# A change to a kernel

A Trainium2 kernel in raw Bass. Each change is traced through the code before it is run; then its result is given, and at the end why.

## The inputs

From the reference program:

~~~python
kernel_name = 'mk_early_fusion_d1_tok_img768_r4_2a2ab4'
~~~

The reference program's inputs, by name, type and shape:

~~~text
x: float32 [32, 3, 96, 96]
txt: float32 [32, 128, 192]
L0_tok_ln1_g: float32 [768]
L0_tok_ln1_b: float32 [768]
L0_tok_W_lin: float32 [768, 192]
L0_tok_b_lin: float32 [192]
L0_tok_ln2_g: float32 [192]
L0_tok_ln2_b: float32 [192]
L0_tok_pos_embedding: float32 [1, 37, 192]
L0_tok_cls_token: float32 [1, 1, 192]
L0_attn_Wq: float32 [192, 192]
L0_attn_bq: float32 [192]
L0_attn_Wk: float32 [192, 192]
L0_attn_bk: float32 [192]
L0_attn_Wv: float32 [192, 192]
L0_attn_bv: float32 [192]
L0_ffn_ln1_g: float32 [192]
L0_ffn_ln1_b: float32 [192]
L0_ffn_in_w: float32 [576, 192]
L0_ffn_in_b: float32 [576]
L0_ffn_out_w: float32 [192, 192]
L0_ffn_out_b: float32 [192]
L0_ffn_mlp_w1: float32 [192, 768]
L0_ffn_mlp_b1: float32 [768]
L0_ffn_mlp_w2: float32 [768, 192]
L0_ffn_mlp_b2: float32 [192]
L0_ffn_ln2_g: float32 [192]
L0_ffn_ln2_b: float32 [192]
L0_ffn_gate_w: float32 [4, 192]
L0_ffn_gate_b: float32 [4]
L0_ffn_exp_w1: float32 [4, 192, 768]
L0_ffn_exp_b1: float32 [4, 768]
L0_ffn_exp_w2: float32 [4, 768, 192]
L0_ffn_exp_b2: float32 [4, 192]
~~~

## The kernel

This version passes the check below. Parts that the changes do not touch are left out, as marked.

~~~python
from contextlib import ExitStack
import numpy as np
import concourse.bass as bass
from concourse import mybir
F32 = mybir.dt.float32
F32R = mybir.dt.float32r
ALU = mybir.AluOpType
ACT = mybir.ActivationFunctionType
AX_X = mybir.AxisListType.X
I32 = mybir.dt.int32
P = 128
B = 32
# ... lines 13 to 15 left out
S = NIMG + NTXT
SE = S + S % 2
D = 192
DA = D + 1
PD = 768
HID = 768
# ... lines 22 to 25 left out
PAIRS = B // 2
KP = PD // P
KH = HID // P
KD = (128, 64)
KA = (128, 65)
EPS = 1e-5
TB = 120
TG = 4
GT = TB * TG
GROUPS = B * S // GT
# ... lines 36 to 43 left out
FULL = (ROWS * TOPK) // GT
HALVES = NE - 1
TILES = FULL + HALVES
# ... lines 47 to 50 left out
BLOCKS = LIST_ROWS // GT
FILL = 3
assert BLOCKS % FILL == 0 and BLOCKS // FILL == PAIRS - 1
FILLED = 16 * (BLOCKS + 1)
# ... lines 55 to 85 left out
        self.sem, self.eng, self.base, self.k = sem, eng, 0, 0
# ... lines 87 to 95 left out
def build_program(nc, a, out):
    ctx = ExitStack()
    def sem(name):
        return ctx.enter_context(nc.semaphore(name))
    def sb(stack, name, shape, dt=F32):
        return stack.enter_context(nc.sbuf_tensor(name, shape, dt))
# ... lines 102 to 106 left out
    PS = ctx.enter_context(nc.psum_tensor("PS", [P, 8, 512], F32))
# ... lines 108 to 111 left out
    b1c = sb(ctx, "b1c", [P, NF, KH])
    g2c = sb(ctx, "g2c", [P, 2])
    b2c = sb(ctx, "b2c", [P, 2])
    gwf = sb(ctx, "gwf", [P, 2, NE])
    gbb = sb(ctx, "gbb", [P, NE])
    token_id = sb(ctx, "token_id", [TB, GROUPS, TG], I32)
    one = ExitStack()
# ... lines 119 to 160 left out
    setup = ExitStack()
# ... lines 162 to 166 left out
    setup.close()
    runs = {}
    for tensor, cols in ((setup_consts, SETUP_COLS), (consts, CONST_COLS)):
        at = 0
# ... lines 171 to 197 left out
    XNTS = (XNT, XNTB)
    sb(one, "gap", [P, 4310 - 2 * PD - KP * P - (1 + PTILES) * D - 9 * PTILES])
    rw1 = sb(one, "rw1", [P, NF, 2, HID])
    rw2 = sb(one, "rw2", [P, NF, KH, D])
    rb2 = sb(one, "rb2", [1, D])
    one.close()
    two = ctx
    w1r = sb(two, "w1r", [P, 3, 4, HID], F32R)
    stage = ExitStack()
    w1s = sb(stage, "w1s", [P, 2, 4, HID], F32R)
    stage.close()
# ... lines 209 to 213 left out
    w2r = sb(two, "w2r", [P, NF, KH, 2 * D], F32R)
    b2r = sb(two, "b2r", [P, D], F32R)
# ... lines 216 to 218 left out
    earlier = sb(two, "earlier", [TB, TB], F32R)
# ... lines 220 to 241 left out
    tile_i = sb(two, "tile_i", [TB, TILES])
    tile_rows = sb(two, "tile_rows", [TB, TILES])
# ... lines 244 to 247 left out
    ntile = sb(two, "ntile", [TB, NE])
    ahead = sb(two, "ahead", [TB, LISTS])
    jump = sb(two, "jump", [TB, LISTS])
    full = sb(two, "full", [TB, NE])
    taken = sb(two, "taken", [TB, NE])
    left = sb(two, "left", [TB, LISTS])
    lists_at = sb(two, "lists_at", [TB, (LATE + HALVES) * LISTS])
    of_list = sb(two, "of_list", [TB, LATE + HALVES, LISTS])
    tile_expert = sb(two, "tile_expert", [TB, TILES])
    tile_start = sb(two, "tile_start", [TB, TILES])
    one_hot = sb(two, "one_hot", [TB, TILES, NE])
    plan = sb(two, "plan", [TB, 2, TILES], I32)
    cs4 = sb(two, "cs4", [TB, TG, NE])
    cs = sb(two, "cs", [TB, TILES, TG])
    ids = sb(two, "ids", [TB, TILES, TG], I32)
# ... lines 263 to 268 stand in the diff
    sb(two, "spare_two", [P, 2 * TG * D - TG * RC - 480 - (3 * NE * NE + 4 * NE + 2 * HALVES + 1 + 2 * (LATE + HALVES) * LISTS
                                                           - NE * NE - TILES * (2 * NE - 1) - 12)])
    X = sb(two, "X", [TB, XBUF, TG, D])
    GF = sb(two, "GF", [P, 3, GT])
    GH0 = sb(two, "GH0", [P, KH, GT], F32R)
    GL0 = sb(two, "GL0", [P, KH, GT], F32R)
    R1 = sb(two, "R1", [TB, TG, RC])
    R2 = sb(two, "R2", [TB, TG, RC])
    R = (R0, R1, R2)
    GH1 = sb(two, "GH1", [P, KH, GT], F32R)
    GL1 = sb(two, "GL1", [P, KH, GT], F32R)
    XT = sb(two, "XT", [P, 2, GT], F32R)
    GH, GL = (GH0, GH1), (GL0, GL1)
    setup_in = sem("setup_in")
    const_in = sem("const_in")
# ... lines 284 to 313 left out
    pool_step = sem("pool_step")
# ... lines 315 to 331 left out
    h1_stored = sem("h1_stored")
# ... lines 333 to 367 left out
    filled = sem("filled")
# ... lines 369 to 371 left out
    actT_ready = sem("actT_ready")
    zfT_ps = sem("zfT_ps")
    zf_ready = sem("zf_ready")
# ... lines 375 to 382 left out
    up_ps = sem("up_ps")
    gelu_ready = sem("gelu_ready")
    high_ready = sem("high_ready")
    hid_ready = sem("hid_ready")
    down_ps = sem("down_ps")
    down_read = sem("down_read")
    var2_ready = sem("var2_ready")
    rstd2_ready = sem("rstd2_ready")
    z2_ready = sem("z2_ready")
    base_stored = [sem(f"base_stored{b}") for b in range(XBUF)]
    plan_ready = sem("plan_ready")
    rows_in = [sem("rows_in0"), sem("rows_in1")]
    w1_stored = sem("w1_stored")
    w1_in = [sem("w1_in0"), sem("w1_in1")]
    meta_ready = sem("meta_ready")
# ... lines 398 to 403 stand in the diff
    def patch_bank(t):
        return 0 if t == 6 else 4
    def token_bank(t):
        return {PTILES - 2: 1, PTILES - 1: 5}.get(t, 2 + t % 2)
    def copies_up_to(g, on_act):
        return sum((k in ON_ACT) == on_act for k in range(g + 1))
    def probT_views(g):
        u, c = g // 3, g % 3
        t, r = TILE_OF[u // 2], u % 2
        src = PS[:, 4 + g % 2, 0:3 * P]
        dst = PT[:, 3 * r + c, :, :]
        if t < 2:
# ... lines 416 to 421 stand in the diff
        return 4 if n < GROUPS - 2 else 7
    def xbuf(i):
        return (i + 1) % 2
    block = ctx.enter_context(nc.Block())
    NVEC = 13
    def bc(ap, n):
        return ap.rearrange("(o d) -> o d", o=1).to_broadcast([n, ap.shape[-1]])
    @block.sync
    def _(sp):
        def load_patches(t):
            if t >= PBUF:
                sp.wait_ge(xnT_ps, t - PBUF + 1)
            sp.dma_start(XPS[t % PBUF][:, :], a["patches"][P * t:P * t + P, :]).then_inc(patches_in[t % PBUF], 16)
        def load_text(i):
            sp.dma_start(H[:, 0:2, :], a["txt"][bass.ds(2 * i, 2)].rearrange("b p d -> p b d")).then_inc(txt_in, 16)
# ... lines 437 to 458 left out
        for k in range(2):
            sp.dma_start(ow[64 * k:P, k, :], a["out_wT"][P * k:P * k + KD[k], :]).then_inc(ow_in, 16)
# ... lines 461 to 468 left out
        def h1_store(i, more):
            sp.wait_ge(h1_ready, i + 1)
            store_tile(i, H1, h1_out, h1_stored)
# ... lines 472 to 485 left out
        def load_raw(f):
            s = raw_in[f]
            w1 = a["mlp_w1"] if f == 0 else a["exp_w1"][f - 1]
            w2 = a["mlp_w2"] if f == 0 else a["exp_w2"][f - 1]
            sp.dma_start(rw1[:, f, 0, :], w1[0:P, :]).then_inc(s, 16)
            for r in range(2):
                sp.dma_start(rw1[64 * r:64 * r + 64, f, 1, :], w1[P:D, :]).then_inc(s, 16)
            sp.dma_start(rw2[:, f, :, :], w2.rearrange("(k p) d -> p k d", p=P)).then_inc(s, 16)
# ... lines 494 to 500 left out
        vec(gwf[:, 0, :], a["gate_wT"][0:P, :])
        for r in range(2):
            vec(gwf[64 * r:64 * r + 64, 1, :], a["gate_wT"][P:D, :])
# ... lines 504 to 510 left out
        def fill(n):
            for k in range(FILL):
                to = listd[bass.ds(n * FILL * GT + k * GT, GT), :].rearrange("(a p) c -> p a c", p=TB)
                sp.dma_start(to, empty[:, :, :]).then_inc(filled, 16)
        sp.wait_ge(empty_ready, 3)
        sp.dma_start(out[ROWS:ROWS + GT, :].rearrange("(a p) d -> p a d", p=TB), empty[:, :, 0:D]).then_inc(filled, 16)
        fill(0)
        fill(PAIRS - 2)
        with sp.Fori(1, PAIRS - 3) as i:
# ... lines 520 to 522 left out
        x1_store(PAIRS - 4)
        h1_store(PAIRS - 2, True)
        fill(PAIRS - 3)
# ... lines 526 to 530 left out
        assert XBUF * GT <= (PAIRS - 3) * 2 * S
        sp.wait_ge(x1_stored, (PAIRS - 3) * 48 + 1)
        for n in range(XBUF):
            load_x(n)
        x1_store(PAIRS - 3)
        h1_store(PAIRS - 1, False)
        x1_store(PAIRS - 2)
        x1_store(PAIRS - 1)
        sp.wait_ge(x1_stored, PAIRS * 48 + 1)
# ... lines 540 to 562 left out
        sp.wait_ge(filled, FILLED)
# ... lines 564 to 568 left out
        for i in range(2, TILES):
# ... lines 570 to 574 left out
            sp.wait_ge(up_ps, (GROUPS + i - 1) * KH)
# ... lines 576 to 579 left out
        for w in range(2):
            sp.wait_ge(added[w], 16 * adds_to(TILES - 1 - (TILES - 1 - w) % 2))
        assert nvec[0] == NVEC, nvec
    @block.gpsimd
    def _(pool):
# ... lines 585 to 610 left out
        nc.gpsimd.memset(eps_half[:, :], -0.5).then_inc(pool_step, 1)
        nc.gpsimd.memset(XA[:, :, D:DA], 1.0).then_inc(pool_step, 1)
        nc.gpsimd.iota(head_at[:, :], [[-HD, 4]], base=64, channel_multiplier=1).then_inc(pool_step, 1)
# ... lines 614 to 617 left out
        nc.gpsimd.memset(PX[:, :, :, S:NTXT + 64], 0.0).then_inc(pool_step, 1)
# ... lines 619 to 625 left out
        last.then_inc(pool_step, 1)
        pool.wait_ge(pool_step, 5)
# ... lines 628 to 688 left out
        rstd(1, 3)
        yrstd(8)
        patch_tokens(8)
        body(0, first=True)
        with pool.Fori(1, PAIRS - 1) as i:
            body(i)
        body(PAIRS - 1, lin=False)
        pool.wait_ge(x1_ready, PAIRS)
        nc.gpsimd.memset(euler[:, :, :], float(np.e)).then_inc(phase_done, 1)
        nc.gpsimd.memset(tri[:, :, :], 1.0).then_inc(pool_step, 1)
        pool.wait_ge(pool_step, 6)
        nc.gpsimd.affine_select(out=tri[:, :, :], in_=tri[:, :, :], compare_op=ALU.is_gt, fill=0.0, base=0,
                                pattern=[[1, LISTS], [-1, LISTS]], channel_multiplier=0).then_inc(pool_step, 1)
        nc.gpsimd.memset(earlier_f[:, :], 1.0).then_inc(pool_step, 1)
        pool.wait_ge(pool_step, 8)
# ... lines 704 to 711 stand in the diff
            nc.gpsimd.memset(expert_no[:, e:e + 1], float(e))
            nc.gpsimd.memset(expert_no[:, NE + e:NE + e + 1], float(NE + e))
        nc.gpsimd.memset(halved[:, :, 0:1], 0.0)
        nc.gpsimd.memset(halved[:, 0, 1:3], -1.0)
        nc.gpsimd.memset(halved[:, 1, 1:2], -float(GT // 2))
        nc.gpsimd.memset(halved[:, 1, 2:3], -float(GT))
        for k in range(TOPK):
            last = nc.gpsimd.memset(nth[:, k:k + 1], float(k))
        nc.gpsimd.iota(plan[:, 0, :], [[1, TILES]], base=0, channel_multiplier=0)
        nc.gpsimd.iota(plan[:, 1, :], [[GT, TILES]], base=0, channel_multiplier=0).then_inc(pool_step, 1)
        def rows_to_out(n):
            nc.gpsimd.dma_start(out[n * GT:n * GT + GT, :].rearrange("(a p) d -> p a d", p=TB), X[:, n % XBUF, :, :],
                                accum_op=ALU.add).then_inc(base_stored[n % XBUF], 16)
        def lexp(n):
            pool.wait_ge(ldiff_ready, n + 1)
# ... lines 727 to 750 left out
        pool.wait_ge(filled, FILLED)
        pool.wait_ge(h1_stored, PAIRS * 48 + 1)
# ... lines 753 to 775 left out
        for i in range(2, TILES):
            add_tile(i, TG * (i - 2))
    @block.scalar
    def _(act):
        def copy(dst, src, scale=1.0):
            return nc.scalar.activation(dst, src, ACT.Copy, scale=scale)
        def scores_of_tokens():
            act.wait_ge(setup_ps, 2)
            copy(AT[:, 0, :], PS[:, 0, 0:DA], float(D) ** -0.5)
            copy(AT[0:65, 1, :], PS[0:65, 0, DA:2 * DA], float(D) ** -0.5).then_inc(setup_act, 1)
        def value_bias_T():
            act.wait_ge(setup_ps, 4)
            copy(vbT[:, 0, :], PS[:, 0, 0:P])
            copy(vbT[:, 1, :], PS[:, 0, P:2 * P]).then_inc(setup_act, 1)
        def transposed(dst, bank, rows, ready):
            copy(dst[:, 0, :, :], PS[:, bank, 0:2 * D].rearrange("p (b c) -> p b c", b=2))
            copy(dst[0:rows, 1, :, :], PS[0:rows, bank + 1, 0:2 * D].rearrange("p (b c) -> p b c", b=2)).then_inc(ready, 1)
        def exps(i, u):
# ... lines 794 to 796 left out
            for c in range(3):
                for r in range(2):
                    to = r * (NTXT + 64)
                    last = nc.scalar.activation(PX[:, u % 2, c, to:to + S], PS[:, 2 * (u % 2) + r, c * S:(c + 1) * S], ACT.Exp,
                                                bias=nb[:, u, 3 * r + c:3 * r + c + 1], scale=-1.0)
            last.then_inc(prob_ready, 1)
        def probsT(i, *gs):
            for g in gs:
                act.wait_ge(probT_ps, i * 18 + g + 1)
                copy(*probT_views(g)).then_inc(probT_act_ready, 1)
        def bias_rows():
            act.wait_ge(setup_first_in, 16)
            copy(lnp_rep[:, :, :], lnp_b[:, :].unsqueeze(2).to_broadcast([P, KP, P]))
            copy(fb_rep[:, 0, :], fb[:, 0:1].to_broadcast([P, P]))
            copy(fb_rep[0:64, 1, :], fb[0:64, 1:2].to_broadcast([64, P])).then_inc(bias_rows_ready, 1)
        def patch_weights(ks):
            act.wait_ge(setup_first_in, 16)
            act.wait_ge(const_first_in, 16)
            for k in ks:
                last = copy(wpatch[:, k, :], wlin[:, k, :], lnp_g[:, k:k + 1])
            last.then_inc(wpatch_ready, 1)
        def weights_high():
            act.wait_ge(setup_in, 16)
            for k in range(2):
                for to, w in ((wqkr, wqk[:, k, :, :]), (wvr, wv[:, k, :])):
                    last = copy(to[:, 2 * k], w, fg[:, k:k + 1])
            last.then_inc(high_weights_ready, 1)
        def centred(t):
            act.wait_ge(mean_ready, t + 1)
            x = XPS[t % PBUF]
            nc.scalar.activation(x[:, :], x[:, :], ACT.Identity, bias=pneg[:, t:t + 1], scale=1.0).then_inc(xn_ready, 1)
        def ynormed(t):
# ... lines 829 to 831 left out
            nc.scalar.activation(YN[:, t % 3, :], YR[:, t % 3, :], ACT.Identity, bias=ynb[:, t:t + 1],
                                 scale=yrs[:, t:t + 1]).then_inc(ynorm_ready, 1)
        def xnT(t):
# ... lines 835 to 837 left out
            to, bank = XNTS[t % 2], patch_bank(t)
            copy(to[:, 0:4, :], PS[:, bank, :].rearrange("p (k c) -> p k c", k=4))
            copy(to[:, 4:6, :], PS[:, bank + 1, 0:2 * P].rearrange("p (k c) -> p k c", k=2)).then_inc(xnT_ready, 1)
# ... lines 841 to 843 left out
        def lin_y(j, m):
            act.wait_ge(lin_y_ps, j * 2 + m + 1)
            copy(YB[0:KA[m], m, :, :], PS[0:KA[m], 6 + m, 0:2 * S].rearrange("p (b q) -> p b q", b=2)).then_inc(lin_y_ready, 1)
        def lin_v(j):
            act.wait_ge(lin_v_ps, j + 1)
            copy(VL[:, 0:2, :], PS[:, 6, 0:2 * D].rearrange("p (b d) -> p b d", b=2))
            copy(VL[:, 2, :], PS[:, 7, 0:D]).then_inc(lin_v_ready, 1)
        def lin_m(j):
            act.wait_ge(lin_m_ps, j * 2 + 1)
            copy(MT[:, :, 0:S], PS[:, 6, 0:2 * S].rearrange("p (b q) -> p b q", b=2))
            act.wait_ge(lin_m_ps, j * 2 + 2)
            for b in range(2):
                own = slice(64 * b, 64 * b + NIMG)
                last = copy(MI[own, b, 0:S], PS[own, 7, 0:S])
            last.then_inc(lin_m_ready, 1)
        def zT(j):
            act.wait_ge(zT_ps, j + 1)
            copy(ZH[:, :], PS[:, 6, 0:2 * D])
            copy(ZS[0:64, :], PS[0:64, 7, 0:2 * D]).then_inc(zT_high, 1)
        def queries(j):
            for v, m in enumerate((0, 0, 2)):
                act.wait_ge(qk_ps, j * 4 + QK_ORDER.index(m) + 1)
                to = Q[:, v, :].rearrange("p (b q) -> p b q", b=2)[:, :, 0:S]
                nc.scalar.activation(to, PS[:, qk_bank(m), 0:2 * SE].rearrange("p (b q) -> p b q", b=2)[:, :, 0:S], ACT.Identity,
                                     bias=qb[:, v:v + 1], scale=own[:, v % 2:v % 2 + 1]).then_inc(q_ready, 1)
        def contextsT(i, b):
            act.wait_ge(ctxT_ps, i * 2 + b + 1)
            src = PS[:, 2 * b, 0:2 * D].rearrange("p (c q) -> p c q", c=2)
            copy(CT[:, 0:2, P * b:P * b + P], src[:, :, 0:P])
            copy(CT[:, 0:2, 2 * P + 64 * b:2 * P + 64 * b + NIMG], src[:, :, P:S]).then_inc(ctxT_ready, 1)
        def w1_high(f):
            if f == 1:
                act.wait_ge(h1_ready, PAIRS)
            if f == 0:
                act.wait_ge(v_ready, PAIRS)
                act.wait_ge(ub_ready, PAIRS)
            act.wait_ge(raw_in[f], 64)
            for k in range(2):
                last = copy(w1_parts(f)[:, 2 * k, :], rw1[:, f, k, :])
            last.then_inc(w1hi_ready, 1)
        def w2_high(f):
            copy(w2r[:, f, :, 0:D], rw2[:, f, :, :]).then_inc(w2hi_ready, 1)
# ... lines 886 to 959 left out
        centred(7)
        xnT(6)
        ynormed(5)
        xnT(7)
        centred(8)
        ynormed(6)
        zT(0)
        xnT(8)
        queries(0)
        ynormed(7)
        ynormed(8)
        body(0)
        with act.Fori(1, PAIRS - 1) as i:
            body(i)
        last_body(PAIRS - 1)
# ... lines 975 to 987 stand in the diff
            act.wait_ge(zfT_ps, n + 1)
            for k in range(2):
                last = scaled(k, ZF[0:KD[k], k, :])
            last.then_inc(zf_ready, 1)
        def row_high(i):
            at, n = xbuf(i), rows_of(i)
            act.wait_ge(actT_ps, GROUPS + i + 1)
            act.wait_ge(actT_ready, GROUPS + i)
            for k, high in ((0, XH[:, at, 0:n]), (1, XS[0:64, at, 0:n])):
# ... lines 997 to 1006 stand in the diff
                act.wait_ge(gelu_ready, n * KH + m + 1 + 2)
                copy(GH[0][:, m, :], GF[:, m % 3, :]).then_inc(high_ready, 1)
        def step(n, at):
            mlp_gelus(n, range(KH))
            if n + 1 < GROUPS:
                token_high(n + 1, 1 - at)
            else:
                row_high(0)
            if n > 0:
                gate_input(n - 1)
            if n == 0:
                w1_high(NF - 1)
                for f in range(1, NF):
                    w2_high(f)
        for n in range(GROUPS):
            step(n, n % 2)
        row_high(1)
        def turn(i):
            base = (GROUPS + i + 1) * KH
            if i == TILES - 2:
                row_high_out(i)
            if i + 1 in (0, EARLY):
                act.wait_ge(plan_ready, 1 if i < 0 else 2)
            e = act.value_load(plan[0:1, 0, i + 1:i + 2], min_val=0, max_val=NE - 1)
            for m in range(KH):
                gelu(base, m, b1c[:, bass.ds(e + 1, 1), m:m + 1].rearrange("p a b -> p (a b)"), rows_of(i + 1))
                if m % 2 == 0:
# ... lines 1034 to 1040 stand in the diff
            if 0 <= i < TILES - 2:
                row_high_out(i)
        def row_high_out(i):
            at, q = i % 2, i // 2
            act.wait_ge(meta_ready, i + 1)
            if q > 0:
                act.wait_ge(added[at], 16 * adds_to(i - 2))
            for t in range(parts_of(i)):
                act.wait_ge(down_ps, GROUPS * TG + parts_to(i) + t + 1)
                nc.scalar.activation(YO[:, at, t, :], PS[0:TB, 4 + t, 0:D], ACT.Copy, scale=cs[:, i, t:t + 1]).then_inc(high_out, 1)
        for i in range(-1, TILES - 1):
            turn(i)
        row_high_out(TILES - 1)
    @block.vector
    def _(dve):
        steps = Steps(dve_step, dve)
        tt, ts, cp = nc.vector.tensor_tensor, nc.vector.tensor_scalar, nc.vector.tensor_copy
        stt = nc.vector.scalar_tensor_tensor
        def own_masks():
            dve.wait_ge(pool_step, 5)
            steps.link(ts(head_at[:, :], head_at[:, :], 31, None, ALU.bitwise_and))
            steps.link(ts(own[:, :], head_at[:, :], HD, None, ALU.is_lt))
        def patch_weights(ks):
            dve.wait_ge(setup_first_in, 16)
            dve.wait_ge(const_first_in, 16)
            for k in ks:
                last = ts(wpatch[:, k, :], wlin[:, k, :], lnp_g[:, k:k + 1], None, ALU.mult)
# ... lines 1068 to 1076 left out
        def pair_biases():
# ... lines 1078 to 1081 left out
            ts(qb[:, 0:2], own[:, 0:2], qkb[:, 0:1], None, ALU.mult)
            ts(qb[:, 2:3], own[:, 0:1], qkb[:, 2:3], None, ALU.mult)
            nc.vector.memset(mx[:, 0, 0:1], 0.0).then_inc(h1_stored, 1)
# ... lines 1085 to 1094 left out
        def stats(j, k, src, n):
# ... lines 1096 to 1101 left out
            ts(ve[:, k - 1, 0:n], mv[:, k - 1, 0:n, 1], EPS, None, ALU.add).then_inc(var_ready[k], 1)
        def normed(j, k, src, dst, n):
            dve.wait_ge(rstd_ready[k], j + 1)
            for t in range(n):
                last = ts(dst(t), src(t), mv[:, k - 1, t, 0:1], rs[:, k - 1, t:t + 1], ALU.subtract, ALU.mult)
            return last
        def patch_stats(t):
# ... lines 1109 to 1113 left out
            ts(pneg[:, t:t + 1], pmv[:, t, 0:1], -1.0, None, ALU.mult).then_inc(mean_ready, 1)
            ts(pve[:, t:t + 1], pmv[:, t, 1:2], EPS, None, ALU.add).then_inc(pvar_ready, 1)
        def token_stats(t):
# ... lines 1117 to 1124 left out
            ts(yneg[:, t:t + 1], ymv[:, t, 0:1], -1.0, None, ALU.mult)
            ts(yve[:, t:t + 1], ymv[:, t, 1:2], EPS, None, ALU.add).then_inc(yvar_ready, 1)
# ... lines 1127 to 1136 left out
        def lin_out(j):
            dve.wait_ge(lin_ps, j + 1)
            dve.wait_ge(h1_stored, j * 48 + 1)
# ... lines 1140 to 1151 left out
            ts(ve[:, 4, :], mv[:, 3, :, 1], 1.0 + EPS, EPS * EPS, ALU.mult, ALU.add).then_inc(var_ready[5], 1)
            ts(ve[:, 3, :], mv[:, 3, :, 1], EPS, None, ALU.add).then_inc(var_ready[4], 1)
# ... lines 1154 to 1161 left out
        def z_out(j):
            dve.wait_ge(rstd_ready[5], j + 1)
            for t in range(3):
                last = ts(Z[:, t, :], H1[:, t, :], mv[:, 3, t, 0:1], rs[:, 4, t:t + 1], ALU.subtract, ALU.mult)
# ... lines 1166 to 1182 left out
        def keys(j, m):
            dve.wait_ge(qk_ps, j * 4 + QK_ORDER.index(m) + 1)
            for at, key, n in ((0, P, NIMG), (NIMG, 0, S)):
                cols = PS[:, qk_bank(m), 0:2 * SE].rearrange("p (b q) -> p b q", b=2)[:, :, key:key + n]
                last = ts(K[:, m // 2, :, at:at + n], cols, qkb[:, m:m + 1], -HEAD_SCALE, ALU.add, ALU.mult)
# ... lines 1188 to 1314 left out
        before = steps.base + steps.k
        N_STEPS = 7
        with dve.Fori(1, PAIRS - 2) as i:
# ... lines 1318 to 1320 left out
        steps.at(before + (PAIRS - 3) * N_STEPS)
        body(PAIRS - 2, more=False)
        last_body(PAIRS - 1)
        x1_out(PAIRS - 1)
        steps.at(steps.base + steps.k)
        def token_low(n, at):
            dve.wait_ge(actT_hi, n + 1)
            tt(XL[:, at, :], PS[:, 0, 0:GT], XH[:, at, :].bitcast(F32), ALU.subtract)
            tt(XS[64:P, at, :], PS[0:64, 1, 0:GT], XS[0:64, at, :].bitcast(F32), ALU.subtract).then_inc(actT_ready, 1)
        nc.vector.memset(mx[:, 0, 0:1], 0.0).then_inc(hid_ready, 3)
        nc.vector.memset(mx[:, 0, 1:2], 0.0).then_inc(gelu_ready, 2)
        nc.vector.memset(mx[:, 0, 2:3], 0.0).then_inc(down_read, 4)
        cp(pad[:, :], ident[:, 0:1]).then_inc(phase_done, 1)
        token_low(0, 0)
        dve.wait_ge(phase_done, 3)
        steps.link(nc.vector.memset(b2r[:, :].bitcast(F32), 0.0))
        dve.wait_ge(vec_in, NVEC * 16)
# ... lines 1338 to 1344 stand in the diff
        def row_low(i):
            at, n = xbuf(i), rows_of(i)
            dve.wait_ge(actT_hi, GROUPS + i + 1)
            tt(XL[:, at, 0:n], ZF[:, 0, 0:n], XH[:, at, 0:n].bitcast(F32), ALU.subtract)
            tt(XS[64:P, at, 0:n], ZF[0:64, 1, 0:n], XS[0:64, at, 0:n].bitcast(F32), ALU.subtract).then_inc(actT_ready, 1)
        def mlp_hidden(n, ms):
            for m in ms:
                dve.wait_ge(high_ready, n * KH + m + 1)
                tt(GL[0][:, m, :], GF[:, m % 3, :], GH[0][:, m, :].bitcast(F32), ALU.subtract).then_inc(hid_ready, 1)
        def row_hidden(i, at, ms):
            base, n = (GROUPS + i) * KH, rows_of(i)
            for m in ms:
                if m % 2 == 0:
                    dve.wait_ge(high_ready, GROUPS * KH + i * (KH // 2) + m // 2 + 1)
                else:
                    dve.wait_ge(gelu_ready, base + m + 1 + 2)
                    steps.link(cp(GH[at][:, m, 0:n], GF[:, m % 3, 0:n]))
                tt(GL[at][:, m, 0:n], GF[:, m % 3, 0:n], GH[at][:, m, 0:n].bitcast(F32), ALU.subtract).then_inc(hid_ready, 1)
        def mlp_sum(n):
            for t in range(TG):
                dve.wait_ge(down_ps, n * TG + t + 1)
            if n == 0:
                dve.wait_ge(x1_stored, PAIRS * 48 + 1)
                dve.wait_ge(h1_stored, PAIRS * 48 + 1)
# ... lines 1369 to 1372 left out
        def mlp_stats(n, ts):
            for t in ts:
                last = nc.vector.bn_stats(st2[:, t, :], X[:, n % XBUF, t, :])
            steps.link(last)
        def mlp_moments():
# ... lines 1378 to 1381 left out
            ts(ve2[:, :], mv2[:, :, 1], EPS, None, ALU.add).then_inc(var2_ready, 1)
        def x2_normed(n):
# ... lines 1384 to 1387 left out
            for t in range(TG):
                last = ts(to[:, t, 0:D], X[:, n % XBUF, t, :], mv2[:, t, 0:1], rs2[:, t:t + 1], ALU.subtract, ALU.mult)
            last.then_inc(z2_ready, 1)
            cp(to[:, :, D + NE].bitcast(I32), token_id[:, n, :])
        def routing(n):
# ... lines 1393 to 1405 left out
            ts(sel[:, :], rank[:, :, :].rearrange("p t e -> p (t e)"), float(TOPK), None, ALU.is_lt).then_inc(sel_ready, 1)
# ... lines 1407 to 1449 left out
        def start_of_tile(lo, n, lists, to):
# ... lines 1451 to 1456 left out
            steps.link(ts(plan[:, 1, lo:lo + n], tile_start[:, 0:n], float(LIST_ROWS - GT), None, ALU.min))
        def plan_early():
# ... lines 1459 to 1461 left out
            steps.link(ts(taken[:, :], ahead[:, 0:NE], -1.0, None, ALU.mult))
            steps.link(ts(taken[:, :], taken[:, :], float(EARLY), 0.0, ALU.add, ALU.max))
# ... lines 1464 to 1468 left out
        def plan_late_counts():
            length_of_lists()
            tiles_of_lists(ntile, ALU.is_gt, 0)
            steps.link(ts(jump[:, 0:NE], jump[:, 0:NE], float(GT // 2), None, ALU.subtract))
# ... lines 1473 to 1476 left out
        def plan_late_slots():
# ... lines 1478 to 1481 left out
            steps.link(ts(split[:, :], ahead[:, NE:NE + 1], -float(LATE), 0.0, ALU.add, ALU.max))
# ... lines 1483 to 1485 left out
        def plan_late_tiles():
            n = LATE + HALVES
            start_of_tile(EARLY, n, LISTS, of_list[:, :, :])
            tt(one_hot[:, EARLY:TILES, :], of_list[:, :, 0:NE], of_list[:, :, NE:LISTS], ALU.add)
            steps.link(ts(tile_start[:, 0:n], tile_expert[:, 0:n], float(NE), -float(NE), ALU.is_ge, ALU.mult))
            tt(plan[:, 0, EARLY:TILES], tile_expert[:, 0:n], tile_start[:, 0:n], ALU.add).then_inc(plan_ready, 1)
# ... lines 1492 to 1535 left out
        def rows_next(i):
            if i < TILES:
                row_low(i)
                row_meta(i, i % 2, i // 2)
        def turn_before_first():
# ... lines 1541 to 1543 left out
            rows_next(1)
# ... lines 1545 to 1548 left out
        def turn(i):
            if i == TILES - 2:
                row_out(i, (0, 1))
            if i + 1 < TILES:
                row_hidden(i + 1, (i + 1) % 2, HALF[0])
# ... lines 1554 to 1557 left out
                row_hidden(i + 1, (i + 1) % 2, HALF[1])
            if i == FULL:
                rows_next(i + 2)
            if i != TILES - 2:
                row_out(i, (0, 1))
            if i < FULL:
                rows_next(i + 2)
# ... lines 1565 to 1581 left out
        for i in range(1, TILES):
            turn(i)
    @block.tensor
    def _(pe):
        def mm(o, l, r, start=True, stop=True):
            return nc.tensor.matmul(o, l, r, start=start, stop=stop)
        def tr(o, x, rows=P):
            return nc.tensor.transpose(o, x, ident[0:rows, 0:rows])
        def keep_running(bank, n, at=0):
            for _ in range(n):
                tr(PS[:, bank, at:at + P], ident[:, :])
        pe.wait_ge(ident_ready, 2)
        def scores_of_tokens():
            pe.wait_ge(setup_in, 16)
            for m in range(2):
                for k in range(2):
                    last = mm(PS[0:KA[m], 0, m * DA:(m + 1) * DA], wqa[0:KD[k], k, P * m:P * m + KA[m]], wka[0:KD[k], k, :], k == 0, k == 1)
            last.then_inc(setup_ps, 1)
        def patch_bias():
            pe.wait_ge(const_first_in, 16)
            pe.wait_ge(bias_rows_ready, 1)
            for k in range(KP):
                last = mm(PS[:, 1, 0:D], lnp_rep[:, k, :], wlin[:, k, :], k == 0, k == KP - 1)
            last.then_inc(setup_ps, 1)
        def biases():
            pe.wait_ge(lin_bias_ready, 1)
            for m in range(4):
                for k in range(2):
                    mm(PS[:, 1, 2 * D + m:2 * D + m + 1], wqk[0:KD[k], k, m, :], fb[0:KD[k], k:k + 1], k == 0, k == 1)
            for k in range(2):
                last = mm(PS[:, 1, D:2 * D], fb_rep[0:KD[k], k, :], wv[0:KD[k], k, :], k == 0, k == 1)
# ... lines 1613 to 1617 left out
        def output_bias():
            pe.wait_ge(setup_act, 2)
            pe.wait_ge(ow_in, 32)
            for k in range(2):
                last = mm(PS[:, 0, 2 * P:2 * P + D], vbT[:, k, :], ow[:, k, :], k == 0, k == 1)
            last.then_inc(setup_ps, 1)
        def transpose_set(x, bank, rows, ps):
            for k in range(2):
                w = rows[k]
                o = PS[0:w, bank + k, 0:2 * D].rearrange("p (b c) -> p b c", b=2)
# ... lines 1628 to 1631 left out
        def scores(i, s):
# ... lines 1633 to 1635 left out
            for c in range(3):
# ... lines 1637 to 1639 left out
                for g in range(4):
                    rows = slice(32 * g, 32 * g + 32)
                    q, k = Q[rows, c, :], K[rows, c // 2, :, (1 - g % 2) * NIMG:(1 - g % 2) * NIMG + S]
                    if t < 2:
                        last = mm(PS[:, g, c * S:c * S + S], q[:, D * t:D * t + P], k[:, t, :])
                    else:
                        for b in range(2):
                            last = mm(PS[64 * b:64 * b + 64, g, c * S:c * S + S], q[:, D * b + P:D * b + D], k[:, b, :])
# ... lines 1648 to 1664 left out
        def patches_T(t):
# ... lines 1666 to 1668 left out
            elif t > 0:
# ... lines 1670 to 1673 left out
        def patch_tokens(t):
# ... lines 1675 to 1680 left out
            for k in range(KP):
                last = mm(o, XNTS[t % 2][:, k, :], wpatch[:, k, :], k == 0, k == KP - 1)
# ... lines 1683 to 1688 left out
        def lin_y(j, core):
            pe.wait_ge(xaT_ready, j + 1)
            for m in range(2):
                for k in range(2):
                    last = mm(PS[0:KA[m], 6 + m, 0:2 * S].rearrange("p (b q) -> p b q", b=2), AT[0:KA[k], k, P * m:P * m + KA[m]],
                              XAT[0:KA[k], k, :, 0:S], k == 0, k == 1)
                last.then_inc(lin_y_ps, 1)
        def lin_v(j, part):
            pe.wait_ge(lin_y_ready, j * 2 + part + 1)
            if part == 0:
                for b in range(2):
                    for k in range(2):
                        mm(PS[:, 6, b * D:(b + 1) * D], XAT[0:KA[k], k, b, 0:P], wva[0:KA[k], k, :], k == 0, k == 1)
            else:
                for k in range(2):
                    for b in range(2):
                        last = mm(PS[64 * b:64 * b + 64, 7, 0:D], XAT[0:KA[k], k, b, P:D], wva[0:KA[k], k, :], k == 0, k == 1)
                last.then_inc(lin_v_ps, 1)
        def lin_m(j):
            pe.wait_ge(lin_v_ready, j + 1)
            for b in range(2):
                for k in range(2):
                    last = mm(PS[:, 6, b * S:(b + 1) * S], XAT[0:KA[k], k, b, 0:P], YB[0:KA[k], k, b, :], k == 0, k == 1)
            last.then_inc(lin_m_ps, 1)
            for k in range(2):
                for b in range(2):
                    last = mm(PS[64 * b:64 * b + 64, 7, 0:S], XAT[0:KA[k], k, b, P:D], YB[0:KA[k], k, b, :], k == 0, k == 1)
            last.then_inc(lin_m_ps, 1)
        def lin_tokens(j, b):
# ... lines 1718 to 1720 left out
            mm(o, MT[:, b, q], VL[:, b, :], True, False)
            mm(o, MI[:, b, q], VL[:, 2, :], False, True)
            if b == 1:
                q = slice(P, D)
                image_out = [PS[64 * c:64 * c + 64, 6 + c, D:2 * D] for c in range(2)]
                for c in range(2):
                    mm(image_out[c], MT[:, c, q], VL[:, c, :], True, False)
                for c in range(2):
                    last = mm(image_out[c], MI[:, c, q], VL[:, 2, :], False, True)
                last.then_inc(lin_ps, 1)
        def z_T(j):
            pe.wait_ge(z_ready, j + 1)
            transpose_set(Z, 6, KD, zT_ps)
        def split_product(o, ws, cols, weights_stay):
            zh, zl, zs = (cols(t) for t in (ZH, ZL, ZS))
            parts = ((ws[:, 0], zh), (ws[:, 1], zh), (ws[:, 0], zl), (ws[:, 2], zs), (ws[:, 3], zs))
            for n, (w, z) in enumerate(parts):
                last = mm(o, *((w, z) if weights_stay else (z, w)), n == 0, n == 4)
            return last
        def queries_keys(j, ms):
            for m in ms:
# ... lines 1742 to 1754 left out
        def contexts_T(i, b):
# ... lines 1756 to 1760 left out
            for c in range(3):
# ... lines 1762 to 1764 left out
                bank, col = (2 * b, c * D) if c < 2 else (1, b * D)
                for k in range(2):
                    for j in range(4):
                        half, r = j // 2, j % 2
                        last = mm(PS[32 * j:32 * j + 32, bank, col:col + S], VX[:, k, b, 4 * c + j, :],
# ... lines 1770 to 1784 left out
        def project(i):
            pe.wait_ge(cnT_ready, i + 1)
            for t in range(3):
                o = PS[:, 4, t * D:(t + 1) * D] if t < 2 else PS[:, 5, 0:D]
                for k in range(2):
                    last = mm(o, CNT[:, k, P * t:P * t + P], ow[:, k, :], k == 0, k == 1)
# ... lines 1791 to 1916 left out
        pe.wait_ge(qk_zeroed, 1)
        queries_keys(0, QK_ORDER)
        patch_tokens(8)
        body(0, first=True)
        with pe.Fori(1, PAIRS - 1) as i:
            body(i)
        last_body(PAIRS - 1)
        def transpose_group(x, ps, parts=TG):
            for t in range(parts):
                for k in range(2):
                    last = tr(PS[0:KD[k], k, TB * t:TB * t + TB], x[:, t, P * k:P * k + KD[k]], TB)
            last.then_inc(ps, 1)
        def tokens_in(n):
            pe.wait_ge(x_in[n % XBUF], 16 * (n // XBUF) + 16)
            transpose_group(X[:, n % XBUF, :, :], actT_ps)
# ... lines 1932 to 1966 stand in the diff
                pe.wait_ge(down_read, s * TG + 3 + 1)
                if n > 0:
# ... lines 1969 to 1975 stand in the diff
            o, w = PS[0:TB, prefix_bank(n), PREFIX_AT:PREFIX_AT + TG * NE], TG * NE
            if d == 0:
                pe.wait_ge(sel_ready, n + 1)
                pe.wait_ge(down_read, s * TG + 3 + 1)
                if n > 0:
                    pe.wait_ge(prefix_read_done, n)
                mm(o, earlier[:, :], sel[:, :], True, False)
            else:
                mm(o[:, NE * d:w], ones[0:TB, :], sel[:, 0:w - NE * d], False, d == TG - 1)
            if d == TG - 1:
                o = PS[0:TB, prefix_bank(n), PREFIX_AT + w:PREFIX_AT + w + NE]
                for t in range(TG):
                    last = mm(o, ones[0:TB, :], sel[:, NE * t:NE * t + NE], t == 0, t == TG - 1)
                last.then_inc(prefix_ps, 1)
        mlp_w1 = lambda part, m: w1r[:, 0, part, P * m:P * m + P]
        mlp_w2 = lambda k, n: w2r[:, 0, k, 0:n]
        def gated_T(n):
            pe.wait_ge(z2_ready, n + 1)
            pe.wait_ge(actT_ready, n + 3 if n + 1 < GROUPS else n + 4)
            transpose_group(R[n % RBUF], zfT_ps)
# ... lines 1996 to 2015 stand in the diff
                for t in range(TG):
                    gate(n - 1, n, t)
                rows_T(1)
            down(n, GH[0], GL[0], mlp_w2, b2r[:, :], (3,), n - 2 if n > 1 else None)
        tokens_in(0)
        keep_running(6, 8)
        pe.wait_ge(phase_done, 3)
        pe.wait_ge(w1lo_ready, W1_ORDER.index(0) + 1)
        for n in range(GROUPS):
            step(n, n % 2)
        def second(i):
            at, last = i % 2, GROUPS - 1
            if i == EARLY:
                pe.wait_ge(plan_ready, 2)
            if i == 0:
                pe.wait_ge(plan_ready, 1)
# ... lines 2032 to 2047 stand in the diff
                down(GROUPS + i, GH[at], GL[at], w2, None, (2,), last - 2 + i if i in (1, 2) else None)
            if i == 3:
                pe.wait_ge(prefix_read_done, GROUPS)
            if i < FULL:
                down(GROUPS + i, GH[at], GL[at], w2, None, (3,))
        def turn(i):
            at, last = i % 2, GROUPS - 1
            if i == TILES - 2:
                second(i)
            if i + 1 < TILES:
# ... lines 2058 to 2067 stand in the diff
            turn(i)
    ctx.close()
_RENAMED = {
    "txt": "txt", "lnp_g": "L0_tok_ln1_g", "lnp_b": "L0_tok_ln1_b", "W_lin": "L0_tok_W_lin", "b_lin": "L0_tok_b_lin",
    "ln2_g": "L0_tok_ln2_g", "ln2_b": "L0_tok_ln2_b", "pos": "L0_tok_pos_embedding", "cls": "L0_tok_cls_token",
    "Wq": "L0_attn_Wq", "bq": "L0_attn_bq", "Wk": "L0_attn_Wk", "bk": "L0_attn_bk", "bv": "L0_attn_bv",
    "f1_g": "L0_ffn_ln1_g", "f1_b": "L0_ffn_ln1_b", "in_b": "L0_ffn_in_b", "out_b": "L0_ffn_out_b",
    "mlp_w1": "L0_ffn_mlp_w1", "mlp_b1": "L0_ffn_mlp_b1", "mlp_w2": "L0_ffn_mlp_w2", "mlp_b2": "L0_ffn_mlp_b2",
    "f2_g": "L0_ffn_ln2_g", "f2_b": "L0_ffn_ln2_b", "gate_b": "L0_ffn_gate_b",
    "exp_w1": "L0_ffn_exp_w1", "exp_b1": "L0_ffn_exp_b1", "exp_w2": "L0_ffn_exp_w2", "exp_b2": "L0_ffn_exp_b2",
}
_TRANSPOSED = {"WvT": "L0_attn_Wv", "in_wT": "L0_ffn_in_w", "out_wT": "L0_ffn_out_w", "gate_wT": "L0_ffn_gate_w"}
def attention_constants(np_, v):
    f = np_.zeros
    c = {name: f((128,) + shape, np_.float32) for name, shape in SETUP_COLS + CONST_COLS}
    c["wlin"][:] = v["W_lin"].reshape(KP, 128, D).transpose(1, 0, 2)
# ... lines 2084 to 2089 left out
    for k in range(2):
        rows, n = slice(128 * k, 128 * k + KD[k]), KD[k]
        for name, w, bias in (("wqa", "Wq", "bq"), ("wka", "Wk", "bk")):
            c[name][0:n, k, 0:D], c[name][0:n, k, D] = v[w][rows], v[bias][rows]
        c["wva"][0:n, k] = v["WvT"][rows]
        for at in range(0, 128, n):
# ... lines 2096 to 2136 left out
~~~

## The check

Each version is built for the chip and then run in the instruction-level simulator with its race detector on. The run must end, and the outputs must be finite and agree with the reference within bounds. A version can fail by a data race, a semaphore race, a deadlock, NaN or inf, wrong values, a read of memory that it has not written, or a refusal by the build. The simulator fills memory that was never written with NaN and refuses most reads of bytes that still belong to an earlier tile.

## Change 1, to the kernel above

~~~diff
--- before.py
+++ after.py
@@ -263,6 +263,10 @@
     XH = sb(two, "XH", [P, 2, GT], F32R)
     XL = sb(two, "XL", [P, 2, GT], F32R)
     XS = sb(two, "XS", [P, 2, GT], F32R)
+    stage = ExitStack()
+    sb(stage, "first_of_ZF", [P, GT])
+    XTP = sb(stage, "XTP", [P, GT], F32R)
+    stage.close()
     ZF = sb(two, "ZF", [P, 2, GT])
     earlier_f = ZF[0:TB, 0, 0:TB]
     R0 = sb(two, "R0", [TB, TG, RC])
@@ -398,6 +402,7 @@
     b2_in = [sem(f"b2_in{b}") for b in range(4)]
     high_out = sem("high_out")
     y_ready = sem("y_ready")
+    xt_ready = sem("xt_ready")
     added = [sem("added0"), sem("added1")]
     def qk_bank(m):
         return (2, 7, 6, 3)[m]
@@ -416,6 +421,7 @@
             return dst[:, :, D * t:D * t + P], src.rearrange("p (h q) -> p h q", h=3)
         return dst.rearrange("p h (b q) -> p h b q", b=2)[:, :, :, P:D], src.rearrange("p (h b q) -> p h b q", h=3, b=2)
     HALF = (range(KH // 2), range(KH // 2, KH))
+    UP_BANK = (2, 3, 0, 1, 2, 3)
     GATE_AT = 2 * D
     PREFIX_AT = GATE_AT + TG * NE
     def prefix_bank(n):
@@ -704,8 +710,6 @@
         nc.gpsimd.affine_select(out=earlier_f[:, :], in_=earlier_f[:, :], compare_op=ALU.is_gt, fill=0.0, base=0,
                                 pattern=[[1, TB]], channel_multiplier=-1).then_inc(pool_step, 1)
         pool.wait_ge(pool_step, 9)
-        nc.gpsimd.memset(ZF[64:P, 1, :], 0.0).then_inc(pool_step, 1)
-        pool.wait_ge(pool_step, 10)
         for e in range(NE):
             nc.gpsimd.memset(region[:, e:e + 1], float(e * REGION))
             nc.gpsimd.memset(carry[:, e:e + 1], float(e * REGION))
@@ -975,13 +979,15 @@
         def token_high(n, at):
             act.wait_ge(actT_ps, n + 1)
             copy(XH[:, at, :], PS[:, 0, 0:GT])
+            copy(XTP[64:P, :], PS[0:64, 1, 0:GT]).then_inc(xt_ready, 1)
             copy(XS[0:64, at, :], PS[0:64, 1, 0:GT]).then_inc(actT_hi, 1)
+        act.wait_ge(filled, FILLED)
+        act.wait_ge(h1_stored, PAIRS * 48 + 1)
         token_high(0, 0)
         act.wait_ge(x1_ready, PAIRS)
         nc.scalar.activation(ones[:, :], ident[:, 0:TB], ACT.Copy, scale=0.0, bias=1.0).then_inc(phase_done, 1)
         act.wait_ge(phase_done, 3)
         w2_high(0)
-        act.wait_ge(filled, FILLED)
         def scaled(k, to, n=GT):
             return nc.scalar.activation(to, PS[0:KD[k], k, 0:n], ACT.Identity, bias=b2c[0:KD[k], k:k + 1], scale=g2c[0:KD[k], k:k + 1])
         def gate_input(n):
@@ -997,10 +1003,11 @@
                 scaled(k, ZF[0:KD[k], k, 0:n], n)
                 last = scaled(k, high, n)
             last.then_inc(actT_hi, 1)
+            scaled(1, XT[64:P, at, 0:n], n).then_inc(xt_ready, 1)
         def gelu(base, m, bias, n=GT):
             act.wait_ge(up_ps, base + m + 1)
             act.wait_ge(hid_ready, base + m + 1)
-            nc.scalar.activation(GF[:, m % 3, 0:n], PS[:, 2 + m % 2, 0:n], ACT.Gelu, bias=bias, scale=1.0).then_inc(gelu_ready, 1)
+            nc.scalar.activation(GF[:, m % 3, 0:n], PS[:, UP_BANK[m], 0:n], ACT.Gelu, bias=bias, scale=1.0).then_inc(gelu_ready, 1)
         def mlp_gelus(n, ms):
             for m in ms:
                 gelu(n * KH, m, b1c[:, 0, m:m + 1])
@@ -1034,7 +1041,7 @@
                     n = rows_of(i + 1)
                     act.wait_ge(gelu_ready, base + m + 1 + 2)
                     copy(GH[(i + 1) % 2][:, m, 0:n], GF[:, m % 3, 0:n]).then_inc(high_ready, 1)
-                if m == KH // 2 - 1 and i == 1:
+                if m == KH - 1 and i == 1:
                     gate_input(GROUPS - 1)
             if i >= 0 and i + 2 < TILES:
                 row_high(i + 2)
@@ -1338,7 +1345,7 @@
         steps.link(cp(b2r[0:1, :], rb2[:, :]))
         tt(b2r[32:33, :], rb2[:, :], b2r[0:1, :].bitcast(F32), ALU.subtract)
         w2_low(0)
-        dve.wait_ge(pool_step, 11)
+        dve.wait_ge(pool_step, 10)
         cp(earlier[:, :], earlier_f[:, :])
         cp(tile_i[:, :], plan[:, 0, :])
         cp(tile_rows[:, :], plan[:, 1, :])
@@ -1932,35 +1939,53 @@
         def rows_T(i):
             pe.wait_ge(rows_in[i % 2], 16 * (i // 2) + 16)
             transpose_group(RT[:, i % 2, :, :], actT_ps, parts_of(i))
-        def up(s, at, w, ms, gate_of=None):
+        def up(s, at, w, gate_of=None):
             n = rows_of(s - GROUPS)
-            xh, xl, xs = XH[:, at, 0:n], XL[:, at, 0:n], XS[:, at, 0:n]
-            for m in ms:
-                o = PS[:, 2 + m % 2, 0:n]
-                pe.wait_ge(gelu_ready, s * KH + m + 1)
-                mm(o, w(0, m), xh, True, False)
-                mm(o, w(0, m), xl, False, False)
-                mm(o, w(1, m), xh, False, False)
-                mm(o, w(2, m), xs, False, False)
-                mm(o, w(3, m), xs, False, True).then_inc(up_ps, 1)
-                if gate_of is not None and m >= KH - TG:
-                    gate(gate_of, s, m - KH + TG)
-        def down(s, gh, gl, w, bias, ts, prefix_of=None, gate_of=None):
-            for t in ts:
-                bank = PS[0:TB, 4 + t, :]
+            xh, xl, xs = (x[:, at, 0:n] for x in (XH, XL, XS))
+            xt = XT[:, at, 0:n] if s >= GROUPS else XTP
+            for pair in range(0, KH, 2):
+                for m in (pair, pair + 1):
+                    o = PS[:, UP_BANK[m], 0:n]
+                    if m < 2:
+                        pe.wait_ge(gelu_ready, s * KH + m + 1)
+                    elif m > 3:
+                        pe.wait_ge(gelu_ready, s * KH + m - 1)
+                    elif s == GROUPS:
+                        pe.wait_ge(actT_ready, GROUPS + 2)
+                        pe.wait_ge(xt_ready, GROUPS + 2)
+                    elif s < GROUPS and s > 1:
+                        pe.wait_ge(zf_ready, s - 1)
+                    mm(o, w(0, m), xh, True, False)
+                    mm(o, w(0, m), xl, False, False)
+                    mm(o, w(1, m), xh, False, False)
+                    mm(o, w(2, m), xs, False, False)
+                pe.wait_ge(xt_ready, s + 1)
+                mm(PS[:, UP_BANK[pair], 0:n], w(3, pair)[0:64], xs[0:64], False, True).then_inc(up_ps, 1)
+                mm(PS[:, UP_BANK[pair + 1], 0:n], w(3, pair + 1)[64:P], xt[64:P], False, True).then_inc(up_ps, 1)
+                if gate_of is not None and pair > 0:
+                    for t in (pair - 2, pair - 1):
+                        gate(gate_of, s, t)
+        def down_product(s, gh, gl, w, bias, t, k):
+            bank = PS[0:TB, 4 + t, :]
+            if k == 0:
                 pe.wait_ge(down_read, (GROUPS + 1) * TG + parts_to(s - GROUPS - 1) + t + 1)
-                for k in range(KH):
-                    if t == 0:
-                        pe.wait_ge(hid_ready, s * KH + k + 1 + 3)
-                    mm(bank[:, 0:2 * D], gh[:, k, TB * t:TB * t + TB], w(k, 2 * D), k == 0, False)
-                    last = mm(bank[:, 0:D], gl[:, k, TB * t:TB * t + TB], w(k, D), False, bias is None and k == KH - 1)
-                    if prefix_of is not None and k < TG:
-                        prefix(prefix_of, s, k)
-                    if gate_of is not None and k < TG:
-                        gate(gate_of, s, k)
+            if t == 0:
+                pe.wait_ge(hid_ready, s * KH + k + 1 + 3)
+            mm(bank[:, 0:2 * D], gh[:, k, TB * t:TB * t + TB], w(k, 2 * D), k == 0, False)
+            last = mm(bank[:, 0:D], gl[:, k, TB * t:TB * t + TB], w(k, D), False, bias is None and k == KH - 1)
+            if k == KH - 1:
                 if bias is not None:
                     last = mm(bank[:, 0:D], ones[:, :], bias, False, True)
                 last.then_inc(down_ps, 1)
+        def down(s, gh, gl, w, bias, ts, prefix_of=None, rows_next=None):
+            for t in ts:
+                for k in range(KH):
+                    down_product(s, gh, gl, w, bias, t, k)
+                    if prefix_of is not None and k < TG:
+                        prefix(prefix_of, s, k)
+                    if rows_next is not None and t == 0 and k == 2:
+                        pe.wait_ge(gelu_ready, (s + 1) * KH + 4 + 2)
+                        rows_T(rows_next)
         def gate(n, s, t):
             if t == 0:
                 pe.wait_ge(zf_ready, n + 1)
@@ -1969,7 +1994,7 @@
                     pe.wait_ge(ldiff_ready, n)
             o = PS[0:TB, 7, GATE_AT + NE * t:GATE_AT + NE * t + NE]
             for k in range(2):
-                last = mm(o, ZF[:, k, TB * t:TB * t + TB], gwf[:, k, :], k == 0, k == 1)
+                last = mm(o, ZF[0:KD[k], k, TB * t:TB * t + TB], gwf[0:KD[k], k, :], k == 0, k == 1)
             if t == TG - 1:
                 last.then_inc(gate_ps, 1)
         def prefix(n, s, d):
@@ -1996,20 +2021,23 @@
         def step(n, at):
             later = n > 0
             pe.wait_ge(actT_ready, n + 1)
-            up(n, at, mlp_w1, range(KH), n - 2 if n > 1 else None)
+            up(n, at, mlp_w1, n - 2 if n > 1 else None)
             if n == 0:
                 pe.wait_ge(w2lo_ready, 1)
-                pe.wait_ge(pool_step, 11)
-            if n + 1 < GROUPS:
-                tokens_in(n + 1)
-            else:
-                rows_T(0)
+                pe.wait_ge(pool_step, 10)
             if n > 2:
                 pe.wait_ge(prefix_read_done, n - 2)
-            down(n, GH[0], GL[0], mlp_w2, b2r[:, :], (0, 1))
+            for k in range(KH):
+                for t in range(TG - 1):
+                    down_product(n, GH[0], GL[0], mlp_w2, b2r[:, :], t, k)
+                if k == 2:
+                    pe.wait_ge(gelu_ready, n * KH + 4 + 2)
+                    if n + 1 < GROUPS:
+                        tokens_in(n + 1)
+                    else:
+                        rows_T(0)
             if later:
                 gated_T(n - 1)
-            down(n, GH[0], GL[0], mlp_w2, b2r[:, :], (2,))
             if n > 1:
                 pe.wait_ge(ldiff_ready, n - 1)
             if n == GROUPS - 1:
@@ -2032,16 +2060,17 @@
                 pe.wait_ge(w2lo_ready, NF)
             e = pe.value_load(plan[0:1, 0, i:i + 1], min_val=0, max_val=NE - 1)
             w2 = lambda k, n: w2r[:, bass.ds(e + 1, 1), k, 0:n].rearrange("p o c -> p (o c)")
-            if i < TILES - 2 and i != 1:
-                rows_T(i + 2)
+            rows_next = i + 2 if i < TILES - 2 else None
             if i == 0:
                 pe.wait_ge(prefix_read_done, GROUPS - 2)
             if i == 1:
-                down(GROUPS + i, GH[at], GL[at], w2, None, (0,), None, last)
-                rows_T(i + 2)
+                down(GROUPS + i, GH[at], GL[at], w2, None, (0,))
+                for t in range(TG):
+                    gate(last, GROUPS + i, t)
+                rows_T(rows_next)
                 down(GROUPS + i, GH[at], GL[at], w2, None, (1,))
             else:
-                down(GROUPS + i, GH[at], GL[at], w2, None, (0, 1))
+                down(GROUPS + i, GH[at], GL[at], w2, None, (0, 1), None, rows_next)
             if i == 2:
                 pe.wait_ge(ldiff_ready, GROUPS)
             if i < FULL:
@@ -2058,10 +2087,10 @@
                 w1 = lambda part, m: w1r[:, 2 - at, part, P * m:P * m + P]
                 pe.wait_ge(w1_in[1 - at], 16 * ((i + 1) // 2) + 16)
                 pe.wait_ge(actT_ready, GROUPS + i + 2)
-                up(GROUPS + i + 1, xbuf(i + 1), w1, HALF[0])
+                up(GROUPS + i + 1, xbuf(i + 1), w1)
                 if i == 1:
+                    pe.wait_ge(gelu_ready, (GROUPS + i + 1) * KH + 4 + 2)
                     gated_T(last)
-                up(GROUPS + i + 1, xbuf(i + 1), w1, HALF[1])
             if i >= 0 and i != TILES - 2:
                 second(i)
         for i in range(-1, TILES):
~~~

### Trace

1. Hunks in order.
 - XTP is allocated in a closed `stage`, after a [P, GT] filler, so it takes the bytes of ZF[:, 1, :].
 - `xt_ready` and UP_BANK = (2,3,0,1,2,3) are new.
 - The pool memset of ZF[64:P, 1] and one `pool_step` go, so waits drop from 11 to 10.
 - `token_high` adds an ACT copy into XTP[64:P]. The `filled` and `h1_stored` waits now stand before `token_high(0, 0)`.
 - `row_high` adds a `scaled` from PS bank 1 into XT[64:P, at].
 - `gelu` reads UP_BANK[m].
 - `gate_input(GROUPS - 1)` moves to m == KH-1.
 - `up` works in pairs with 64-row last products. `down_product` is split out.
 - `gate` contracts KD[k] rows.
 - `tokens_in`, `rows_T` and `gated_T` move.

2. Is XTP safe against ZF? ZF row 1 is now written only at partitions 0:64 (`ZF[0:KD[k], k, ...]`) and XTP only at 64:128. `earlier_f` is ZF row 0. `gate` reads ZF[0:64, 1], so the removed memset has no reader left among the printed lines. The removed `pool_step` increment matches 11 becoming 10.

3. Is XTP's single buffer overwritten early? `token_high(n+1)` waits `actT_ps` n+2, which comes from transposes issued after `up(n)`. The Trainium skill's TensorE page states that matmuls start and complete in program order, so the reads of `up(n)` are over by then. For the first write, which phase-one buffers share those bytes is in left-out lines. Printed waits cover `filled` and all `h1_stored`.

4. Arithmetic of `up`. Previously w(3)·xs gave low·high plus low·low. Now w(3)[0:64]·xs[0:64], or w(3)[64:P]·xt[64:P], gives low·high, with xt the rounded high part. rw1 row block 1 is loaded twice at 64*r, so both halves carry the same weights. Only the low·low term drops, which is tiny. The 64-row pair writes banks 2 and 3, or 0 and 1, so two row tiles never share a bank.

5. Gelu counts, with a seed of 2.
 - m=0 waits s*KH+1, so gelu 4 of s-1 is done and bank 2 is free. m=1 waits s*KH+2, so gelu 5 is done.
 - m=4 waits s*KH+3, which is gelu 0 of s. m=5 waits s*KH+4, which is gelu 1.
 - `tokens_in(n+1)` waits n*KH+6, which is gelu 3, so banks 0 and 1 have been read. These counts close.

6. Banks 0 and 1 for m=2 and 3 in the token steps. At s=0 and 1, `actT_ready` s+1 follows the XS copy. The XTP copy stands before XS on ACT's FIFO, so it is covered too. At s=2, `zf_ready` 1 covers `gate_input(0)`. At a middle s, `zf_ready` s-1 covers `gate_input(s-2)`, whose transposes came in step s-1. ACT performs it before the gelus of s, so no cycle forms.

7. Can the new down order hang or clobber? `down_product` takes t=0,1,2 for each k, in banks 4, 5 and 6, each with its own `down_read` wait at k=0. The t==0 call waits `hid_ready` s*KH+k+4 before t=1,2 use the same gh and gl. Bank 4's earlier prefix is guarded by `prefix_read_done, n - 2`, and bank 7 by `ldiff_ready`. No overlap is found.

8. Row phase. `row_high(i)` is the new pattern to examine:
 `last.then_inc(actT_hi, 1)`
 `scaled(1, XT[64:P, at, 0:n], n).then_inc(xt_ready, 1)`
 The XT instruction reads PS[0:64, 1] after the `actT_hi` increment. Unlike `token_high`, the extra read stands behind the signal, so `actT_hi`, and DVE's `actT_ready` derived from it, say nothing about it. Every next writer of bank 1 therefore needs `xt_ready` or another order behind the XT read.

9. Writers after `row_high(1)`: `up(GROUPS)` at m=2 waits `xt_ready` GROUPS+2. Writers after `row_high(i+1)`, later tiles: pair 0 waits `xt_ready` s+1 before m=2. For `gated_T(last)` in turn 1, `up(GROUPS+2)` already waited `xt_ready` GROUPS+3, and gelu 3 is waited too. All three are covered.

10. Writer after `row_high(0)`: is it covered? In PE step n = GROUPS-1, `rows_T(0)` is issued at k == 2, followed by the down products of k=3..5, then `gated_T(n - 1)`. That call waits `z2_ready` GROUPS-1 and, with argument GROUPS-2 and n+1 < GROUPS, `actT_ready` (GROUPS-2)+3 = GROUPS+1. This is `row_low(0)`, which itself waits only `actT_hi` GROUPS+1. Then `transpose_group(R[...], zfT_ps)` writes PS[0:64, 1] and bank 0.

11. Could anything else order the XT read before that write? On PE the last `xt_ready` wait is in `up(GROUPS-1)`, value GROUPS, met by token copies alone. GROUPS+1 is first waited in `up(GROUPS)`, after `gated_T`. `xt_ready` is a new name, so no omitted line waits on it. ACT's next work after XT is `gate_input(GROUPS-2)`, which begins with `act.wait_ge(zfT_ps, n + 1)`, a signal from that very `gated_T`. So no later ACT event can reach PE earlier. The `z2_ready` and `hid_ready` waits likewise cannot depend on XT completing. The read of bank 1 by ACT and the PE write of bank 1, same partitions 0:64, are unordered.

12. Did the old code have this hole? There `last.then_inc(actT_hi)` sat on ACT's last PSUM read of `row_high`, and `row_low` reads ZF, so `actT_ready` was enough. The added instruction opens it. DVE's two subtractions probably take longer than XT, so values may come out right, but duration is not an order. The Trainium skill's PSUM page says two engines in one bank and quadrant at once collide.

13. Remaining: `up(GROUPS)` waits `actT_ready` GROUPS+2 from `rows_next(1)` in `turn_before_first`. The lines before that call are left out. Whether a hidden-product wait stands ahead of it cannot be told. In turn 1, gates follow `zf_ready` and stand before `rows_T(3)`, so ZF and banks 0 and 1 are safe.

14. Weighing: the unordered pair at step GROUPS-1 exists on every schedule and is met before the row turns. The forecast is a data race on PSUM bank 1 between the XT read of `row_high(0)` and the transposes of `gated_T(GROUPS - 2)`.

Verdict before the run: it fails with a data race (chance of passing: 12 in 100).

### Result

The version failed with a data race.

~~~text
PsumBankConflict: PSUM bank conflict (core 0): PE WRITE(PS) and the earlier Activation READ(PS) both use PSUM bank 1, partitions 0-31, and nothing orders them: the earlier instruction is Activation instruction #1260 and engine PE is only synchronized with Activation instructions through #1259.
Prior Instruction I-3295 : ACT Activation out=[dt.float32r@XT_set+61920:[[960, 64], [1, 480]]] in=[dt.float32@PS_set+512:[[4096, 64], [1, 480]], dt.float32@b2c_set+1:[[2, 64], [1, 1]], dt.float32@g2c_set+1:[[2, 64], [1, 1]], 0] func=ActivationFunctionType.Identity  update:S[xt_ready]++1
Current Instruction I-11309 :  PE Matmult out=[dt.float32@PS_set+512:[[4096, 64], [1, 120]]] in=[dt.float32@ident_set:[[128, 120], [1, 120]], dt.float32@R0_set+128:[[788, 120], [1, 64]]] start_tensor_calc=True stop_tensor_calc=True is_transpose=True tile_size=(128, 64) tile_position=(0, 0) 
~~~

## Trying a fix

Steps 8 to 11 found this fault. I-3295 is the XT copy of `row_high(0)`, Activation #1260. `actT_hi`, and so `actT_ready`, reaches PE only through #1259, so I-11309, the R0 transpose in `gated_T(GROUPS - 2)`, is unordered. That call needs the matching `xt_ready` count.

~~~diff
--- before.py
+++ after.py
@@ -2018,4 +2018,5 @@
             pe.wait_ge(z2_ready, n + 1)
             pe.wait_ge(actT_ready, n + 3 if n + 1 < GROUPS else n + 4)
+            pe.wait_ge(xt_ready, n + 3 if n + 1 < GROUPS else n + 4)
             transpose_group(R[n % RBUF], zfT_ps)
         def step(n, at):
~~~

Each token or row copy raises `xt_ready` once, so `n + 3` is `GROUPS + 1` at the failing call and includes #1260; the last call asks for `GROUPS + 3`, already awaited by `up`. ACT issues the XT copy directly after `actT_hi` with no wait between, so the new wait adds no cycle. The main risk is a hidden deadlock: `up(GROUPS)` waits for `row_low(1)`, and the lines before `rows_next(1)` are left out. Chance of passing: 80 in 100.

The patched version deadlocked.

~~~text
DeadlockException: Deadlock detected!
simulate(): machine quiescent with 18 timeline(s) still parked — deadlock:
  core 0 I-11388: parked on SemWait { wait: SyncWait { sync_type: semaphore, id: 206, ant_name: Some("actT_ready"), wait_mode: sem_ge_imm, wait_value: Some(13), wait_reg: None }, receive_overhead_ns: 12 }
  core 0 I-1945: parked on SemWait { wait: SyncWait { sync_type: semaphore, id: 225, ant_name: Some("var2_ready"), wait_mode: sem_ge_imm, wait_value: Some(11), wait_reg: None }, receive_overhead_ns: 35 }
  core 0 I-1946: parked on DeviceAcquire { device: Engine { engine: Pool, component: WAIT_STAGE }, role: OTHER, parts: DeviceParts { mask: 65535, mode: 0 } }
  core 0 I-3339: parked on SemWait { wait: SyncWait { sync_type: semaphore, id: 219, ant_name: Some("up_ps"), wait_mode: sem_ge_imm, wait_value: Some(69), wait_reg: None }, receive_overhead_ns: 4 }
[cut]
~~~

### A second try, on top of the first

The first fault is gone: PE has passed `gated_T(GROUPS - 2)`, and a deadlock that the race hid now shows. I-11388 waits for `actT_ready` 13 and I-3339 for `up_ps` 69; the list is cut. With KH = 6, 69 is `GROUPS * KH + 3` for GROUPS = 11: ACT's gelu 2 of `up(GROUPS)`. So 13 is `GROUPS + 2`, the wait that the change put before m = 2. It needs `row_low(1)` in `rows_next(1)`, which likely follows a hidden product needing that gelu, in left-out lines. Banks 0 and 1 do not need it: `row_low` reads ZF, and `row_high(1)` makes the last PSUM reads, ending with XT. `xt_ready` `GROUPS + 2` covers those. Of `actT_ready` the operands of `up(GROUPS)` need only `GROUPS + 1`, already awaited; the next `up` awaits `GROUPS + 2` itself. The line must go.

~~~diff
--- before.py
+++ after.py
@@ -1952,5 +1952,4 @@
                         pe.wait_ge(gelu_ready, s * KH + m - 1)
                     elif s == GROUPS:
-                        pe.wait_ge(actT_ready, GROUPS + 2)
                         pe.wait_ge(xt_ready, GROUPS + 2)
                     elif s < GROUPS and s > 1:
~~~

ACT already stands in the gelus of tile 0, past `row_high(1)`, so `xt_ready` `GROUPS + 2` is met without DVE and PE can issue m = 2. ZF stays guarded, since `row_high(2)` waits for `actT_ready` `GROUPS + 2`. The row turns have not run yet in full, so the moved `gate_input`, the gates of turn 1 and left-out DVE lines may still hold another cycle or race; the printed counts close. Chance of passing: 77 in 100.

The patched version passed the check.

The run confirms that both waits now suffice for the check; the patched version was not run on a chip. The patch cures both faults and keeps the change. `xt_ready` adds order only at `gated_T(GROUPS - 2)`: for the other calls `actT_ready` or an earlier `up` covers it. Removing the early wait gives up no needed order. That a hidden product stood before `rows_next(1)` remains a guess at left-out lines, which the pass fits but does not show.

## Why change 1 failed

The deciding rule for the race is the check's own: accesses by two engines to one PSUM bank and the same partitions need an order. The Trainium skill's PSUM page says the same by bank × quadrant. Before the change, `last.then_inc(actT_hi, 1)` sat on ACT's last PSUM read in `row_high`, so `actT_ready` covered every read.

The second fault follows another rule: a wait must not ask for an event that stands, in its own engine's order, behind work that needs what the waiting engine has yet to issue. PE held back the product at m = 2 of `up(GROUPS)` for `row_low(1)`, while ACT's gelu 2 waited for that product. DVE closes the cycle if it needs that gelu before `rows_next(1)`, which its left-out lines would show. Before the change, m = 2 used bank 2 and waited only for `gelu_ready`.

On a chip the race is real: that page reports an error status and wrong read data on overlap, and a late read would take transposed R data. DVE's two subtractions may hide it in time; not run. The deadlock does not depend on timing.

The trace in hindsight. The forecast was right. Steps 8, 10 and 11 hold and decided it.

Step 13 left a second fault open: it saw that `up(GROUPS)` waits for `actT_ready` GROUPS+2 and that a hidden product might stand ahead of `rows_next(1)`. The first run stopped at the bank conflict and could not settle it. The run with only the `xt_ready` wait added deadlocked at exactly that wait, and the patched version, without it, passed. The question to add there is what the wait protects: the reads of banks 0 and 1 are ACT's, which `xt_ready` GROUPS+2 counts.

Step 12's remark that DVE probably takes longer is a guess that no run shows. Step 3 on the first XTP write rests on left-out lines; the passing run reported no fault there.

To carry over. When a read of a PSUM bank is added behind the instruction that signals the bank's last read, list the next accesses, reads too, that the other engines make to that bank and quadrant, and check that each is ordered after the new read. For each new wait, ask also which accesses it has to guard, since a wait for a later event than that may close a cycle, and check that nothing before the awaited increment needs work queued behind the wait.
